# A change to a kernel

A Trainium2 kernel in raw Bass. Each change is traced through the code before it is run; then its result is given, and at the end why.

## The inputs

From the reference program:

~~~python
kernel_name = 'mk_recurrent_d1_jaxref_r4_19575c'
_drawn_inputs = setup_inputs
def setup_inputs(seed: int=0):
    np.random.seed(seed)
    _w = jnp.asarray
    def _L0_attn_setup():
        import jax, jax.numpy as jnp
        import numpy as np
        def soft_clamp(x, lo, hi, sharpness):
            c = (hi + lo) / 2.0
            r = (hi - lo) / 2.0
            xn = (x - c) / (r + 1e-08)
            return jnp.tanh(xn * sharpness) / sharpness * r + c
        key = jax.random.key(seed)
        ks = jax.random.split(key, 7)
        B, L, D, N = (2, 512, 256, 16)
        x = jax.random.normal(ks[0], (B, L, D), dtype=jnp.float32)
        Wdt = jax.random.normal(ks[1], (D, D), dtype=jnp.float32) * 0.02
        bdt = jnp.full((D,), -2.0, dtype=jnp.float32)
        WB = jax.random.normal(ks[2], (N, D), dtype=jnp.float32) * (1.0 / np.sqrt(D))
        WC = jax.random.normal(ks[3], (N, D), dtype=jnp.float32) * (1.0 / np.sqrt(D))
        A_log = jax.random.normal(ks[4], (D, N), dtype=jnp.float32) * 0.1
        Dp = jnp.full((D,), 0.1, dtype=jnp.float32)
        return {'x': x, 'Wdt': Wdt, 'bdt': bdt, 'WB': WB, 'WC': WC, 'A_log': A_log, 'Dp': Dp}
    _L0_attn_in = _L0_attn_setup()
    def _L0_ffn_setup():
        import jax, jax.numpy as jnp
        import numpy as np
        import math
        N_EXP = 8
        TOP_K = 2
        CAPACITY_FACTOR = 1.25
        def _capacity(num_tokens):
            cap = math.floor(TOP_K * CAPACITY_FACTOR * num_tokens / N_EXP)
            cap += cap % 2
            return int(cap)
        key = jax.random.key(seed)
        k1, k2, k3, k4 = jax.random.split(key, 4)
        B, C, d = (4, 256, 256)
        x = jax.random.normal(k1, (B, C, d), dtype=jnp.float32)
        w_g = jax.random.normal(k2, (d, N_EXP), dtype=jnp.float32) * 0.02
        c_fc = jax.random.normal(k3, (N_EXP, d, 4 * d), dtype=jnp.float32) * 0.02
        c_proj = jax.random.normal(k4, (N_EXP, 4 * d, d), dtype=jnp.float32) * 0.02
        return {'x': x, 'w_g': w_g, 'c_fc': c_fc, 'c_proj': c_proj}
    _L0_ffn_in = _L0_ffn_setup()
    _d = {'L0_attn_x': _L0_attn_in['x'], 'L0_attn_Wdt': _L0_attn_in['Wdt'], 'L0_attn_bdt': _L0_attn_in['bdt'], 'L0_attn_WB': _L0_attn_in['WB'], 'L0_attn_WC': _L0_attn_in['WC'], 'L0_attn_A_log': _L0_attn_in['A_log'], 'L0_attn_Dp': _L0_attn_in['Dp'], 'L0_ffn_w_g': _L0_ffn_in['w_g'], 'L0_ffn_c_fc': _L0_ffn_in['c_fc'], 'L0_ffn_c_proj': _L0_ffn_in['c_proj']}
    _x0 = _d['L0_attn_x']
    _d['L0_attn_x'] = jax.random.normal(jax.random.fold_in(jax.random.key(seed), 1), (4, 1024, 256), dtype=_x0.dtype)
    del _x0
    return _d
def setup_inputs(seed=0):
    import zlib
    import numpy as np
    out = dict(_drawn_inputs(seed))
    spreads = {'L0_attn_bdt': (-2.0, 0.6), 'L0_attn_Dp': (0.10000000149011612, 0.6)}
    factors = {'L0_attn_Wdt': 8.0, 'L0_attn_A_log': 8.0}
    for name, (base, spread) in spreads.items():
        noise = np.random.default_rng([zlib.crc32(name.encode()), seed]).standard_normal(out[name].shape)
        drawn = base * np.exp(spread * noise) if base else spread * noise
        out[name] = jnp.asarray(drawn.astype(out[name].dtype))
    for name, factor in factors.items():
        out[name] = (out[name] * factor).astype(out[name].dtype)
    return out
~~~

## The kernel

This version passes the check below. Parts that the changes do not touch are left out, as marked.

~~~python
from contextlib import ExitStack
import concourse.bass as bass
from concourse import mybir
NB, NT, D, NS = 4, 1024, 256, 16
NE, CAP, FF = 8, 1280, 1024
P = 128
DH = D // P
TOK = NB * NT
TILES = TOK // P
CH = NT // P
HALF = 64
NHALF = NT // HALF
BLK = 16
NBLK = NT // BLK
BPB = P // BLK
QUAD = 4
RING = 2 * BLK
SLOTS = NE * CAP
TS = 256
TPE = CAP // TS
PADROWS = 2 * TS
TRASH = SLOTS + PADROWS
XE_ROWS = TRASH + 2 * TOK
YPAD = 2 * BLK
FC = FF // P
CLAMP = 20.0
DT_LO, DT_HI, SHARP = 0.001, 0.1, 0.5
DT_C, DT_R = (DT_HI + DT_LO) / 2, (DT_HI - DT_LO) / 2
WIN = 2 * BLK - 1
NG = NB * DH
CONSTS = 22
def build(nc, x, wdtT, bdt, wb, wc, a_log, dpar, w_g, c_fc, c_proj, out):
    f32, bf16, i32 = mybir.dt.float32, mybir.dt.bfloat16, mybir.dt.int32
    ALU, ACT, AX = mybir.AluOpType, mybir.ActivationFunctionType, mybir.AxisListType
    ctx = ExitStack()
    with ctx:
        def sb(name, shape, dt=f32):
            return ctx.enter_context(nc.sbuf_tensor(name, shape, dt))
        def sem(name):
            return ctx.enter_context(nc.semaphore(name))
        xe = nc.dram_tensor("xe", (XE_ROWS, D), f32, kind="Internal").ap()
        ye = nc.dram_tensor("ye", (SLOTS, D), f32, kind="Internal").ap()
        feed = nc.dram_tensor("feed", (NHALF + 1, P, 2, NB * DH * HALF), f32, kind="Internal").ap()
        dx = nc.dram_tensor("dx", (NT + YPAD, NB, D), f32, kind="Internal").ap()
        ys = nc.dram_tensor("ys", (NT + YPAD, NB, D), f32, kind="Internal").ap()
        ident = sb("ident", [P, P])
        ones = sb("ones", [P, P])
        bsum = sb("bsum", [P, P])
        winmask = sb("winmask", [P, 8])
        zeros = sb("zeros", [P, 2 * D])
        exps = sb("exps", [P, 2])
        neghalf = sb("neghalf", [P, NB])
        pick = sb("pick", [P, BLK, P])
        dtbias = sb("dtbias", [P, 1])
        a16 = sb("a16", [P, DH * NS])
        be = sb("be", [P, NT, 2])
        ccol = sb("ccol", [P, BLK + NT])
        mv = sb("mv", [P, TILES, 2])
        rstd = sb("rstd", [P, TILES])
        wsel = sb("wsel", [P, 2, TILES])
        src_i = sb("src_i", [P, 2, TILES], i32)
        dst_i = sb("dst_i", [P, 2, TILES], i32)
        ARENA = 40704
        arena = sb("arena", [P, ARENA])
        at = [0]
        def take(n):
            at[0] += n
            assert at[0] <= ARENA, at[0]
            return arena[:, at[0] - n:at[0]]
        SD = NB * DH * HALF
        tanhb = take(2 * P * HALF).rearrange("p (f s t) -> p f s t", f=2, t=HALF)
        stage = take(2 * 2 * SD).rearrange("p (f w s) -> p f w s", f=2, w=2)
        da = take(RING * P).rearrange("p (t d) -> p t d", d=P)
        ur = take(RING * P).rearrange("p (t d) -> p t d", d=P)
        hr = take(RING * P).rearrange("p (t d) -> p t d", d=P)
        win = take(BLK * NG * WIN).rearrange("p (t c g) -> p t c g", g=NG, c=WIN)
        xt = take(DH * TS).rearrange("p (k s) -> p k s", k=DH)
        hid = take(FC * TS).rearrange("p (k s) -> p k s", k=FC)
        xrow = take(2 * D).rearrange("p (c d) -> p c d", c=2)
        yrow = take(2 * D).rearrange("p (c d) -> p c d", c=2)
        wf = sb("wf", [P, DH, FF])
        wp = sb("wp", [P, FC, D])
        yx = take(2 * P).rearrange("p (w d) -> p w d", w=2)
        dxt = take(P)
        vv = take(P)
        junk = take(2 * P).rearrange("p (f d) -> p f d", f=2)
        junkq = take(64)
        ac = take(2)
        tr = take(64)
        qv = take(1)
        mx = take(1)
        sv = take(RING * 2).rearrange("p (t w) -> p t w", w=2)
        cs = take(BLK)
        ring_be = take(RING * 2).rearrange("p (t w) -> p t w", w=2)
        at2 = [0]
        def lay(n):
            at2[0] += n
            assert at2[0] <= ARENA, at2[0]
            return arena[:, at2[0] - n:at2[0]]
        xnat = lay(TILES * D).rearrange("p (b i d) -> p b i d", b=NB, i=CH)
        xnT = lay(CH * DH * NB * P).rearrange("p (i k b t) -> p i k b t", i=CH, k=DH, b=NB)
        spl = lay(CH * DH * NB * P).rearrange("p (i k m) -> p i k m", i=CH, k=DH)
        rel = lay(2 * DH * NB * P).rearrange("p (f k m) -> p f k m", f=2, k=DH)
        fst = lay(2 * 2 * 2 * SD).rearrange("p (f h w s) -> p f h w s", f=2, h=2, w=2)
        sq = lay(DH * NB * P).rearrange("p (k m) -> p k m", k=DH)
        sqb = lay(P)
        dsb = lay(P)
        dxn = lay(2 * NB * D).rearrange("p (f b d) -> p f b d", f=2, b=NB)
        wdt_sb = lay(DH * D).rearrange("p (k m) -> p k m", k=DH)
        wb_sb = lay(DH * 32).rearrange("p (k m) -> p k m", k=DH)
        wc_sb = lay(DH * 32).rearrange("p (k m) -> p k m", k=DH)
        wg_sb = lay(DH * NE).rearrange("p (k m) -> p k m", k=DH)
        dpb = lay(D)
        bdt_sb = lay(DH)
        stats = lay(2 * NB * 6).rearrange("p (f b s) -> p f b s", f=2, b=NB)
        vare = lay(CH * NB).rearrange("p (i b) -> p i b", i=CH)
        JT = TILES
        lg = lay(NE * JT).rearrange("p (e j) -> p e j", e=NE)
        lgw = lay(NE * JT).rearrange("p (e j) -> p e j", e=NE)
        iom = lay(NE * JT).rearrange("p (e j) -> p e j", e=NE)
        iom_i = lay(NE * JT).bitcast(i32).rearrange("p (e j) -> p e j", e=NE)
        tmp = lay(NE * JT).rearrange("p (e j) -> p e j", e=NE)
        ohb = lay(NE * 2 * JT).rearrange("p (e k j) -> p e k j", e=NE, k=2)
        ohf = lay(NE * 2 * JT).rearrange("p (e k j) -> p e k j", e=NE, k=2)
        rkt = lay(NE * 2 * JT).rearrange("p (e k j) -> p e k j", e=NE, k=2)
        tot = lay(NE * 2 * JT).rearrange("p (e k j) -> p e k j", e=NE, k=2)
        inc = lay(NE * 2 * JT).rearrange("p (e k j) -> p e k j", e=NE, k=2)
        keepm = lay(NE * 2 * JT).rearrange("p (e k j) -> p e k j", e=NE, k=2)
        lows = lay(P)
        top = lay(2 * JT).rearrange("p (k j) -> p k j", k=2)
        eix = lay(2 * JT).rearrange("p (k j) -> p k j", k=2)
        rank = lay(2 * JT).rearrange("p (k j) -> p k j", k=2)
        keep = lay(2 * JT).rearrange("p (k j) -> p k j", k=2)
        row = lay(2 * JT).rearrange("p (k j) -> p k j", k=2)
        trash = lay(2 * JT).rearrange("p (k j) -> p k j", k=2)
        trash_i = lay(2 * JT).bitcast(i32).rearrange("p (k j) -> p k j", k=2)
        pw = lay(4 * JT).rearrange("p (k j) -> p k j", k=4)
        alog = lay(DH * NS)
        prologue_words = at2[0]
        at3 = [0]
        def end(n):
            at3[0] += n
            assert at3[0] <= ARENA, at3[0]
            return arena[:, at3[0] - n:at3[0]]
        GR = 4
        xl = end(2 * GR * D).rearrange("p (f g d) -> p f g d", f=2, g=GR)
        yl = end(2 * GR * D).rearrange("p (f g d) -> p f g d", f=2, g=GR)
        g0 = end(2 * GR * D).rearrange("p (f g d) -> p f g d", f=2, g=GR)
        g1 = end(2 * GR * D).rearrange("p (f g d) -> p f g d", f=2, g=GR)
        fm = end(2 * GR * D).rearrange("p (f g d) -> p f g d", f=2, g=GR)
        sl = end(2 * GR * D).rearrange("p (f g d) -> p f g d", f=2, g=GR)
        ol = end(2 * GR * D).rearrange("p (f g d) -> p f g d", f=2, g=GR)
        ps = [ctx.enter_context(nc.psum_tensor(f"ps{i}", [P, 512], f32)) for i in range(8)]
        ld_x = [sem(f"ld_x{k}") for k in range(CH)]
        ld_w = sem("ld_w")
        ld_v = sem("ld_v")
# ... lines 157 to 195 left out
        init_win = sem("init_win")
# ... lines 197 to 199 left out
        v_ready = sem("v_ready")
        m_ready = sem("m_ready")
        s_ready = sem("s_ready")
        ac_ready = sem("ac_ready")
        ta_ps = sem("ta_ps")
# ... lines 205 to 241 left out
        for i in range(TPE):
            work += [("up", i, j, 4) for j in range(FC // 2)] + [("turn", i, 0, 4)] + [("down", i, c, 8) for c in range(2)]
        total = sum(w[3] for w in work)
        by_block, n = [[] for _ in range(BPB)], 0
        for w in work:
            by_block[min(BPB - 1, n * BPB // total)].append(w)
            n += w[3]
        block = ctx.enter_context(nc.Block())
        @block.sync
        def _(sp):
            for i in range(CH):
                sp.dma_start(xnat[:, :, i, :], xn_tok[:, :, i, :]).then_inc(ld_x[i], 16)
            sp.dma_start(wdt_sb, wdtT.rearrange("(k p) m -> p k m", p=P)).then_inc(ld_w, 16)
            sp.dma_start(wb_sb, wb.rearrange("(k p) m -> p k m", p=P)).then_inc(ld_w, 16)
            sp.dma_start(wc_sb, wc.rearrange("(k p) m -> p k m", p=P)).then_inc(ld_w, 16)
            sp.dma_start(wg_sb, w_g.rearrange("(k p) m -> p k m", p=P)).then_inc(ld_w, 16)
            sp.dma_start(bdt_sb, bdt.rearrange("(k p) -> p k", p=P), allow_slow_non_contiguous=True).then_inc(ld_v, 16)
            sp.dma_start(alog.rearrange("p (k n) -> p k n", k=DH), a_log.rearrange("(k p) n -> p k n", p=P)).then_inc(ld_v, 16)
            sp.dma_start(dpb, dpar.rearrange("(a d) -> a d", a=1).broadcast_to([P, D])).then_inc(ld_v, 16)
            sp.wait_ge(memz, 1)
            sp.dma_start(xe[0:TRASH, :].rearrange("(r p) d -> p r d", p=P),
                         zeros[:, 0:D].unsqueeze(1).broadcast_to([P, TRASH // P, D])).then_inc(padz, 16)
            for b in range(NB):
                sp.dma_start(dx[0:YPAD, b, :], zeros[0:YPAD, 0:D]).then_inc(padz, 16)
            for i in range(CH):
                sp.wait_ge(dxn_ready, i + 1)
                sp.dma_start(dx_tok[:, i], dxn[:, i % 2]).then_inc(dx_done[i % 2], 16)
            for i in range(CH):
                sp.wait_ge(fst_ready, i + 1)
                for h in range(2):
                    sp.dma_start(feed[2 * i + h], fst[:, i % 2, h, :, :]).then_inc(fst_done[i % 2], 16)
            sp.dma_start(feed[NHALF], fst[:, 1, 1, :, :]).then_inc(fst_done[0], 16)
            sp.wait_ge(fst_done[0], 16 * (CH + 1))
            sp.wait_ge(fst_done[1], 16 * CH)
            for k in range(2):
                sp.wait_ge(dx_done[k], 16 * CH // 2)
            sp.sem_inc(loop_go, 1)
            sp.wait_ge(loop_go, 5)
            sp.sem_inc(y_out, 1)
            sp.sem_inc(ye_out, 1)
            sp.dma_start(stage[:, 0, :, :], feed[0]).then_inc(stage_in, 16)
            sp.dma_start(xrow, xe[0:TS, :].rearrange("(c p) d -> p c d", p=P)).then_inc(xrow_in, 16)
            sp.wait_ge(xt_tp, 1)
            sp.dma_start(xrow, xe[TS:2 * TS, :].rearrange("(c p) d -> p c d", p=P)).then_inc(xrow_in, 16)
            def load_dx(n, at):
                sp.wait_ge(y_done, n + 1)
                sp.dma_start(dxt, dx[at, :, :].rearrange("t b (k d) -> (t b k) d", k=DH)).then_inc(dx_in, 16)
            def store_y(n, at):
                sp.wait_ge(y_sb, n + 2)
                sp.dma_start(ys[at, :, :].rearrange("t b (k d) -> (t b k) d", k=DH), yx[:, 0, :]).then_inc(y_out, 16)
            with sp.Fori(0, CH) as m:
                sp.wait_ge(mm1_ps, m * (TPE * FC // 2) + 1)
                sp.dma_start(wf[:, :, :], c_fc[bass.ds(m, 1), :, :].rearrange("e (k p) f -> p (e k) f", p=P)).then_inc(wf_in, 16)
                sp.wait_ge(mm2_ps, m * (TPE * 2) + 1)
                sp.dma_start(wp[:, :, :], c_proj[bass.ds(m, 1), :, :].rearrange("e (k p) d -> p (e k) d", p=P)).then_inc(wp_in, 16)
                for g in range(BPB):
                    if g % 4 == 0:
                        f = g // 4
                        sp.wait_ge(tanh_done, m * 2 + f + 1)
                        sp.dma_start(stage[:, 1 - f, :, :].rearrange("p w s -> p (w s)"),
                                     feed[bass.ds(m * 2 + f + 1, 1), :, :, :].rearrange("h p w s -> p (h w s)")).then_inc(stage_in, 16)
                    load_dx(m * BPB + g, bass.ds(m * P + g * BLK, BLK))
                    for kind, i, j, _ in by_block[g]:
                        if kind == "turn":
                            sp.wait_ge(xt_tp, m * TPE + i + 2)
                            sp.dma_start(xrow, xe[bass.ds(m * CAP + (i + 2) * TS, TS), :]
                                         .rearrange("(c p) d -> p c d", p=P)).then_inc(xrow_in, 16)
                        if kind == "down" and j == 1:
                            sp.wait_ge(ye_sb, m * TPE + i + 2)
                            sp.dma_start(ye[bass.ds(m * CAP + i * TS, TS), :]
                                         .rearrange("(c p) d -> p c d", p=P), yrow).then_inc(ye_out, 16)
                    store_y(m * BPB + g, bass.ds(m * P + g * BLK, BLK))
            for n in range(NBLK, NBLK + 2):
                load_dx(n, slice(n * BLK, (n + 1) * BLK))
                store_y(n, slice(n * BLK, (n + 1) * BLK))
            sp.wait_ge(tanh_done, NHALF + 1)
            sp.wait_ge(ta_ps, NT // QUAD + 1)
            sp.wait_ge(y_out, 16 * (NBLK + 2) + 1)
            for i in range(CH):
                if i >= 2:
                    sp.wait_ge(o_ready, i - 1)
                sp.dma_start(xl[:, i % 2], xn_tok[:, :, i, :]).then_inc(fin_x[i % 2], 16)
                sp.dma_start(yl[:, i % 2], ys_tok[:, i]).then_inc(fin_y[i % 2], 16)
                if i >= 1:
                    sp.wait_ge(o_ready, i)
                    sp.dma_start(out_tok[:, :, i - 1, :], ol[:, (i - 1) % 2]).then_inc(o_out[(i - 1) % 2], 16)
            sp.wait_ge(o_ready, CH)
            sp.dma_start(out_tok[:, :, CH - 1, :], ol[:, (CH - 1) % 2]).then_inc(o_out[(CH - 1) % 2], 16)
            for k in range(2):
                sp.wait_ge(o_out[k], 16 * CH // 2)
            sp.wait_ge(padz, 16 * (NB + 1))
            sp.wait_ge(ye_out, 16 * NE * TPE + 1)
        @block.gpsimd
        def _(pool):
            g = nc.gpsimd
            n = [0]
            def made(ins):
                n[0] += 1
                ins.then_inc(consts, 1)
            g.memset(zeros[:, :], 0.0).then_inc(memz, 1)
            made(g.memset(ident[:, :], 0.0))
            made(g.memset(ones[:, :], 1.0))
            made(g.memset(pick[:, :, :], 0.0))
            made(g.memset(bsum[:, :], 0.5))
            made(g.memset(winmask[:, :], 1.0))
            made(g.memset(exps[:, 0:1], -1.0))
            made(g.memset(exps[:, 1:2], -0.5))
            made(g.memset(neghalf[:, :], -0.5))
            made(g.memset(dtbias[:, :], -DT_C * SHARP / (DT_R + 1e-8)))
            made(g.memset(lows, 1.0))
            made(g.memset(keepm, 1.0))
            made(g.memset(ccol[:, 0:BLK], 0.0))
            made(g.iota(iom_i, pattern=[[1, NE], [0, JT]], base=-NE, channel_multiplier=0))
            made(g.iota(trash_i, pattern=[[TOK, 2], [P, JT]], base=TRASH, channel_multiplier=1))
            pool.wait_ge(consts, n[0])
            made(g.affine_select(out=ident[:, :], in_=ident[:, :], compare_op=ALU.not_equal, fill=1.0, base=0,
                                 pattern=[[-1, P]], channel_multiplier=1))
            pk = pick[:, :, :].rearrange("p t (g n) -> p t g n", g=NG)
            made(g.affine_select(out=pk, in_=pk, compare_op=ALU.not_equal, fill=1.0, base=0,
                                 pattern=[[-NG, BLK], [-1, NG], [0, NS]], channel_multiplier=1))
            q4 = bsum[:, :].rearrange("p (b c) -> p b c", b=NB)
            made(g.affine_select(out=q4, in_=q4, compare_op=ALU.is_ge, fill=0.0, base=0,
                                 pattern=[[-32, NB], [0, 32]], channel_multiplier=1))
            made(g.affine_select(out=winmask[:, :], in_=winmask[:, :], compare_op=ALU.is_ge, fill=0.0, base=0,
                                 pattern=[[-NS, NG]], channel_multiplier=1))
            made(g.affine_select(out=lows, in_=lows, compare_op=ALU.is_gt, fill=0.0, base=0,
                                 pattern=[[1, P]], channel_multiplier=-1))
            made(g.memset(keepm[:, :, 0, 0:1], 0.0))
            pool.wait_ge(consts, n[0])
            made(g.affine_select(out=q4, in_=q4, compare_op=ALU.is_ge, fill=0.0, base=31,
                                 pattern=[[32, NB], [0, 32]], channel_multiplier=-1))
            made(g.affine_select(out=winmask[:, :], in_=winmask[:, :], compare_op=ALU.is_ge, fill=0.0, base=NS - 1,
                                 pattern=[[NS, NG]], channel_multiplier=-1))
            assert n[0] == CONSTS, n[0]
            rs = rstd[:, :].rearrange("p (b i) -> p b i", b=NB)
            for i in range(CH):
                pool.wait_ge(stat_ready, i + 1)
                g.tensor_tensor(rs[:, :, i], vare[:, i, :], neghalf[:, :], ALU.pow).then_inc(rstd_ready, 1)
            pool.wait_ge(padz, 16 * (NB + 1))
            pool.wait_ge(route_ready, 1)
            pool.wait_ge(xn_ready, CH)
            for b in range(NB):
                for i in range(CH):
                    for k in range(2):
                        g.indirect_dma_start(
                            out=xe, out_offset=bass.IndirectOffsetOnAxis(ap=dst_i[:, k, b * CH + i:b * CH + i + 1], axis=0),
                            in_=xnat[:, b, i, :], in_offset=None,
                            bounds_check=XE_ROWS - 1, oob_is_err=True).then_inc(scat_done, 16)
            pool.wait_ge(scat_done, 16 * 2 * TILES)
            pool.sem_inc(loop_go, 1)
            pool.wait_ge(loop_go, 5)
            g.memset(win, 0.0).then_inc(init_win, 1)
            g.memset(sv, 1.0).then_inc(init_win, 1)
            pool.wait_ge(init_win, 2)
            pool.sem_inc(win_ready, 1)
            pool.sem_inc(s_ready, BLK)
            def scale_of(slot, count):
                pool.wait_ge(m_ready, count)
                g.tensor_tensor(sv[:, slot, :], mx.broadcast_to([P, 2]), exps[:, :], ALU.pow).then_inc(s_ready, 1)
            def windows(half, ccols, count, blk):
                pool.wait_ge(s_ready, count)
                g.tensor_tensor(cs, ccols, sv[:, half * BLK:(half + 1) * BLK, 1], ALU.mult).then_inc(cs_ready, 1)
                pool.wait_ge(cs_ready, blk)
                pool.wait_ge(y_done, blk + 1)
                g.tensor_tensor(win[:, :, BLK - 1, :], cs.unsqueeze(2).broadcast_to([P, BLK, NG]),
                                winmask[:, :].unsqueeze(1).broadcast_to([P, BLK, NG]), ALU.mult).then_inc(win_ready, 1)
            with pool.Fori(0, NT // RING) as r:
                for k in range(RING):
                    scale_of((k - 1) % RING, r * RING + (k + 1 + BLK))
                    if k % BLK == 0:
                        windows(1 - k // BLK, ccol[:, bass.ds(r * RING + k, BLK)], r * RING + (k + 1 + BLK), r * 2 + (k // BLK + 1))
            scale_of(RING - 1, NT + 1 + BLK)
            windows(1, ccol[:, NT:NT + BLK], NT + 1 + BLK, NBLK + 1)
            pool.wait_ge(ye_out, 16 * NE * TPE + 1)
            pool.wait_ge(tanh_done, NHALF + 1)
            pool.wait_ge(ta_ps, NT // QUAD + 1)
            for i in range(CH):
                if i >= 2:
                    pool.wait_ge(f_ready, NB * (i - 1))
                for b in range(NB):
                    for k, to in enumerate((g0, g1)):
                        g.indirect_dma_start(
                            out=to[:, i % 2, b, :], out_offset=None, in_=ye,
                            in_offset=bass.IndirectOffsetOnAxis(ap=src_i[:, k, b * CH + i:b * CH + i + 1], axis=0),
                            bounds_check=SLOTS - 1, oob_is_err=True).then_inc(fin_g[i % 2], 16)
        @block.vector
        def _(dve):
            v = nc.vector
            links = [0]
            def link(ins):
                links[0] += 1
                ins.then_inc(stat_chain, 1)
                dve.wait_ge(stat_chain, links[0])
            mvt = mv[:, :, :].rearrange("p (b i) s -> p b i s", b=NB)
            def statistics(i):
                dve.wait_ge(ld_x[i], 16)
                for b in range(NB):
                    last = v.bn_stats(out=stats[:, i % 2, b, :], in_=xnat[:, b, i, :])
                link(last)
                for b in range(NB):
                    last = v.bn_aggr(out=mvt[:, b, i, :], in_=stats[:, i % 2, b, :])
                link(last)
                v.tensor_scalar(vare[:, i, :], mvt[:, :, i, 1], 1e-5, None, ALU.add).then_inc(stat_ready, 1)
            def normalize(i):
                dve.wait_ge(rstd_ready, i + 1)
                for b in range(NB):
                    j = b * CH + i
                    last = v.tensor_scalar(xnat[:, b, i, :], xnat[:, b, i, :], mv[:, j, 0:1], rstd[:, j:j + 1],
                                           ALU.subtract, ALU.mult)
                last.then_inc(xn_ready, 1)
                dve.wait_ge(xn_ready, i + 1)
                if i >= 2:
                    dve.wait_ge(dx_done[i % 2], 16 * (i // 2))
                v.tensor_tensor(dxn[:, i % 2, :, :], xnat[:, :, i, :], dpb.unsqueeze(1).broadcast_to([P, NB, D]),
                                ALU.mult).then_inc(dxn_ready, 1)
            dve.wait_ge(ld_v, 48)
            statistics(0)
            for i in range(CH):
                if i + 1 < CH:
                    statistics(i + 1)
                normalize(i)
            dve.wait_ge(consts, CONSTS)
            dve.wait_ge(a_exp, 1)
            v.tensor_scalar(a16[:, :], alog, -1.0 / 16.0, None, ALU.mult).then_inc(a_ready, 1)
            for i in range(CH):
                dve.wait_ge(sp_half, i + 1)
                v.tensor_tensor(spl[:, i], spl[:, i], rel[:, i % 2], ALU.add).then_inc(sp_ready, 1)
                dve.wait_ge(bc_ps, i + 1)
                v.tensor_copy(be[:, i * P:(i + 1) * P, 0], ps[4][:, 0:P])
                v.tensor_copy(ccol[:, BLK + i * P:BLK + (i + 1) * P], ps[4][:, P:2 * P]).then_inc(bc_sb, 1)
            hops = [0]
            def hop(ins):
                hops[0] += 1
                ins.then_inc(rt_chain, 1)
                dve.wait_ge(rt_chain, hops[0])
            dve.wait_ge(lg_ps, 1)
            hop(v.tensor_copy(iom, iom_i))
            hop(v.tensor_copy(trash, trash_i))
            hop(v.tensor_copy(lg, ps[6][:, 0:NE * JT].rearrange("p (j e) -> p e j", e=NE)))
            for k in range(2):
                cur = lg if k == 0 else lgw
                hop(v.tensor_reduce(out=top[:, k, :], in_=cur.rearrange("p e j -> p j e"), axis=AX.X, op=ALU.max))
                hop(v.tensor_tensor(tmp, cur, top[:, k, :].unsqueeze(1).broadcast_to([P, NE, JT]), ALU.is_equal))
                hop(v.tensor_tensor(tmp, tmp, iom, ALU.mult))
                hop(v.tensor_reduce(out=eix[:, k, :], in_=tmp.rearrange("p e j -> p j e"), axis=AX.X, op=ALU.min))
                hop(v.tensor_tensor(ohf[:, :, k, :], iom, eix[:, k, :].unsqueeze(1).broadcast_to([P, NE, JT]), ALU.is_equal))
                if k == 0:
                    hop(v.scalar_tensor_tensor(lgw, ohf[:, :, 0, :], -3e38, lg, ALU.mult, ALU.add))
            v.tensor_tensor(pw[:, 0, :], top[:, 1, :], top[:, 0, :], ALU.subtract).then_inc(gap_ready, 1)
            v.tensor_copy(ohb, ohf).then_inc(rt_in, 1)
            dve.wait_ge(gap_exp, 1)
            hop(v.tensor_scalar(pw[:, 1, :], pw[:, 3, :], 1.0, None, ALU.add))
            hop(v.reciprocal(pw[:, 2, :], pw[:, 1, :]))
            hop(v.tensor_tensor(pw[:, 3, :], pw[:, 3, :], pw[:, 2, :], ALU.mult))
            dve.wait_ge(rank_ps, 1)
            kj = "p e k j -> p (e k j)"
            hop(v.tensor_copy(tot, ps[6][:, :].rearrange("p (e k j) -> p e k j", e=NE, k=2)))
            hop(v.tensor_tensor_scan(inc.rearrange(kj), keepm.rearrange(kj), tot.rearrange(kj), 0.0, ALU.mult, ALU.add))
            hop(v.tensor_tensor(inc, inc, tot, ALU.subtract))
            hop(v.tensor_tensor(inc, inc, ps[7][:, :].rearrange("p (e k j) -> p e k j", e=NE, k=2), ALU.add))
            hop(v.tensor_tensor(inc, inc, ohf, ALU.mult))
            hop(v.tensor_reduce(out=rank, in_=inc.rearrange("p e k j -> p k j e"), axis=AX.X, op=ALU.add))
            hop(v.tensor_scalar(keep, rank, float(CAP), None, ALU.is_lt))
            hop(v.tensor_scalar(row, eix, float(NE), float(CAP), ALU.add, ALU.mult))
            hop(v.tensor_tensor(row, row, rank, ALU.add))
            hop(v.tensor_tensor(rank, row, keep, ALU.mult))
            hop(v.tensor_copy(src_i[:, :, :], rank))
            hop(v.tensor_tensor(row, row, trash, ALU.subtract))
            hop(v.tensor_tensor(row, row, keep, ALU.mult))
            hop(v.tensor_tensor(row, row, trash, ALU.add))
            v.tensor_copy(dst_i[:, :, :], row)
            v.tensor_tensor(wsel[:, :, :], pw[:, 2:4, :], keep, ALU.mult).then_inc(route_ready, 1)
            for i in range(CH):
                dve.wait_ge(th_ready, i + 1)
                if i >= 2:
                    dve.wait_ge(fst_done[i % 2], 32 * (i // 2))
                for h in range(2):
                    to = fst[:, i % 2, h, 0, :].rearrange("p (b k t) -> p k b t", b=NB, k=DH)
                    tv = spl[:, i].rearrange("p k (b h t) -> p h k b t", b=NB, h=2)[:, h]
                    for k in range(DH):
                        last = v.tensor_scalar(to[:, k], tv[:, k], DT_R / SHARP, DT_C, ALU.mult, ALU.add)
                last.then_inc(dt_ready, 1)
                dve.wait_ge(dt_ready, i + 1)
                if i >= 1:
                    dve.wait_ge(sq_ready, i)
                for h in range(2):
                    dtv = fst[:, i % 2, h, 0, :].rearrange("p (b k t) -> p k b t", b=NB, k=DH)
                    to = fst[:, i % 2, h, 1, :].rearrange("p (t b k) -> p k b t", b=NB, k=DH)
                    xv = xnT[:, i].rearrange("p k b (h t) -> p h k b t", h=2)[:, h]
                    for k in range(DH):
                        last = v.tensor_tensor(to[:, k], dtv[:, k], xv[:, k], ALU.mult)
                last.then_inc(fst_ready, 1)
                v.tensor_tensor(sqb, be[:, i * P:(i + 1) * P, 0], be[:, i * P:(i + 1) * P, 0], ALU.mult).then_inc(sqb_ready, 1)
                dve.wait_ge(e_ps, i + 1)
                v.tensor_copy(dsb, ps[5][:, P:2 * P]).then_inc(e_chain, 1)
                dve.wait_ge(e_chain, i + 1)
                v.scalar_tensor_tensor(be[:, i * P:(i + 1) * P, 1], ps[5][:, 0:P], 1.0 / CLAMP ** 2, dsb,
                                       ALU.mult, ALU.mult).then_inc(e_used, 1)
            dve.wait_ge(e_used, CH)
            dve.wait_ge(route_ready, 1)
            dve.sem_inc(loop_go, 1)
            dve.wait_ge(loop_go, 5)
            for s_, c_ in ((T_ready, BLK), (v_ready, BLK), (ac_ready, BLK), (m_ready, BLK), (h_ready, BLK), (q_ready, BLK)):
                dve.sem_inc(s_, c_)
            v.memset(hr, 0.0).then_inc(h_ready, 1)
            v.memset(qv, 1.0).then_inc(q_ready, 1)
            svb = lambda slot: sv[:, slot, :].unsqueeze(2).broadcast_to([P, 2, 32])
            tr2 = tr.rearrange("p (w c) -> p w c", w=2)
            with dve.Fori(0, NT // RING) as r:
                for k in range(RING):
                    before = (k - 1) % RING
                    now = r * RING + (k + 1 + BLK)
                    dve.wait_ge(h_ready, now)
                    if k % QUAD == 0:
                        dve.wait_ge(exp_done, r * (RING // QUAD) + (k // QUAD + 3))
                    v.tensor_tensor(vv, hr[:, before, :], da[:, k, :], ALU.mult).then_inc(v_ready, 1)
                    dve.wait_ge(q_ready, now)
                    v.tensor_scalar(mx, qv, 1.0, None, ALU.max).then_inc(m_ready, 1)
                    dve.wait_ge(v_ready, now)
                    if k % QUAD == 0:
                        dve.wait_ge(u_done, r * (RING // QUAD) + (k // QUAD + 2))
                    v.tensor_tensor_reduce(out=junk[:, 0, :], in0=vv, in1=ur[:, k, :], scale=2.0, scalar=0.0,
                                           op0=ALU.mult, op1=ALU.add, accum_out=ac[:, 1:2])
                    v.tensor_tensor_reduce(out=junk[:, 1, :], in0=vv, in1=vv, scale=1.0, scalar=0.0,
                                           op0=ALU.mult, op1=ALU.add, accum_out=ac[:, 0:1]).then_inc(ac_ready, 1)
                    dve.wait_ge(ac_ready, now)
                    v.transpose(tr, ac.unsqueeze(2).broadcast_to([P, 2, 32])).then_inc(T_ready, 1)
                    dve.wait_ge(s_ready, now)
                    if k % BLK == 0:
                        dve.wait_ge(y_done, r * 2 + (k // BLK + 2))
                        dve.wait_ge(be_stage, r * 2 + (k // BLK + 1))
                    v.scalar_tensor_tensor(hr[:, k, :], vv, sv[:, before, 1:2], ur[:, k, :], ALU.mult, ALU.add)\
                        .then_inc(h_ready, 1)
                    dve.wait_ge(T_ready, now)
                    v.tensor_tensor_reduce(out=junkq.rearrange("p (w c) -> p w c", w=2), in0=tr2, in1=svb(before),
                                           scale=1.0 / CLAMP ** 2, scalar=ring_be[:, k, 1:2],
                                           op0=ALU.mult, op1=ALU.add, accum_out=qv).then_inc(q_ready, 1)
            dve.wait_ge(q_ready, NT + 1 + BLK)
            v.tensor_scalar(mx, qv, 1.0, None, ALU.max).then_inc(m_ready, 1)
            def last_product(i):
                f = i % 2
                dve.wait_ge(silu_done, i + 1)
                dve.wait_ge(fin_x[f], 16 * (i // 2 + 1))
                dve.wait_ge(fin_y[f], 16 * (i // 2 + 1))
                v.tensor_tensor(sl[:, f], sl[:, f], yl[:, f], ALU.mult).then_inc(f_mul, 1)
                dve.wait_ge(f_mul, i + 1)
                if i >= 2:
                    dve.wait_ge(o_out[f], 16 * (i // 2))
                v.tensor_tensor(ol[:, f], sl[:, f], xl[:, f], ALU.add).then_inc(o_ready, 1)
            for i in range(CH):
                f = i % 2
                dve.wait_ge(fin_g[f], 16 * 2 * NB * (i // 2 + 1))
                if i >= 2:
                    dve.wait_ge(silu_done, i - 1)
                for b in range(NB):
                    v.tensor_scalar(fm[:, f, b, :], g0[:, f, b, :], wsel[:, 0, b * CH + i:b * CH + i + 1], None,
                                    ALU.mult).then_inc(f_half, 1)
                for b in range(NB):
                    dve.wait_ge(f_half, NB * i + b + 1)
                    v.scalar_tensor_tensor(fm[:, f, b, :], g1[:, f, b, :], wsel[:, 1, b * CH + i:b * CH + i + 1],
                                           fm[:, f, b, :], ALU.mult, ALU.add).then_inc(f_ready, 1)
                if i >= 1:
                    last_product(i - 1)
            last_product(CH - 1)
        @block.scalar
        def _(act):
            a = nc.scalar
            links = [0]
            def link(ins):
                links[0] += 1
                ins.then_inc(act_chain, 1)
                act.wait_ge(act_chain, links[0])
            act.wait_ge(ld_v, 48)
            act.wait_ge(consts, CONSTS)
            a.activation(alog, alog, ACT.Tanh, scale=0.1).then_inc(a_tanh, 1)
            act.wait_ge(a_tanh, 1)
            a.activation(alog, alog, ACT.Exp, scale=10.0).then_inc(a_exp, 1)
            a.preload_act_table_set("natural_log_exp_and_others")
            for i in range(CH):
                act.wait_ge(xt_ps, i + 1)
                for k in range(DH):
                    last = a.activation(xnT[:, i, k].rearrange("p b t -> p (b t)"), ps[k][:, :], ACT.Copy)
                last.then_inc(xt_sb, 1)
                act.wait_ge(z_ps, i + 1)
                if i >= 2:
                    act.wait_ge(sp_ready, i - 1)
                for k in range(DH):
                    a.activation(rel[:, i % 2, k, :], ps[2 + k][:, :], ACT.Relu, bias=bdt_sb[:, k:k + 1])
                    last = a.activation(spl[:, i, k, :], ps[2 + k][:, :], ACT.Abs, bias=bdt_sb[:, k:k + 1])
                last.then_inc(z_used, 1)
                act.wait_ge(z_used, i + 1)
                link(a.activation(spl[:, i], spl[:, i], ACT.Exp, scale=-1.0))
                a.activation(spl[:, i], spl[:, i], ACT.Ln, bias=1.0).then_inc(sp_half, 1)
            act.wait_ge(gap_ready, 1)
            a.activation(pw[:, 3, :], pw[:, 0, :], ACT.Exp).then_inc(gap_exp, 1)
            for i in range(CH):
                act.wait_ge(sp_ready, i + 1)
                a.activation(spl[:, i], spl[:, i], ACT.Tanh, bias=dtbias[:, :], scale=SHARP / (DT_R + 1e-8)).then_inc(th_ready, 1)
            for i in range(CH):
                act.wait_ge(fst_ready, i + 1)
                if i >= 1:
                    act.wait_ge(e_ps, i)
                for h in range(2):
                    for b in range(NB):
                        last = a.activation(sq.rearrange("p k (b h t) -> p h b k t", b=NB, h=2)[:, h, b],
                                            fst[:, i % 2, h, 1, :].rearrange("p (t b k) -> p b k t", b=NB, k=DH)[:, b],
                                            ACT.Square)
                last.then_inc(sq_ready, 1)
            act.wait_ge(sq_ready, CH)
            act.sem_inc(loop_go, 1)
            act.wait_ge(loop_go, 5)
            act.sem_inc(exp_done, 2)
            act.sem_inc(u_done, 1)
            act.sem_inc(gelu_done, 2)
            act.sem_inc(ye_sb, 1)
            def tanh_ops(f, first, count):
                src = stage[:, f, 0, :].rearrange("p (b k t) -> p b k t", b=NB, k=DH)
                dst = tanhb[:, f, :, :].rearrange("p (b k n) t -> p b k n t", b=NB, k=DH)
                for c in range(first, first + count):
                    k, n_ = divmod(c, NS)
                    last = a.activation(dst[:, :, k, n_, :], src[:, :, k, :], ACT.Tanh, scale=a16[:, c:c + 1])
                return last
            act.wait_ge(a_ready, 1)
            act.wait_ge(stage_in, 16)
            tanh_ops(0, 0, DH * NS).then_inc(tanh_done, 1)
            act.wait_ge(x0_ps, 1)
            a.activation(yx[:, 1, :], ps[3][:, P:2 * P], ACT.Copy).then_inc(y_sb, 1)
            act.wait_ge(xt_tp, 1)
            a.activation(xt.rearrange("p k s -> p (k s)"), ps[6][:, :], ACT.Copy).then_inc(xt_in, 1)
            def y_out_of_psum(n):
                act.wait_ge(y_done, n + 2)
                act.wait_ge(y_out, n * 16 + 1)
                a.activation(yx.rearrange("p w d -> p (w d)"), ps[3][:, 0:2 * P], ACT.Copy).then_inc(y_sb, 1)
# ... lines 675 to 722 left out
        def _(pe):
            t = nc.tensor
            pe.wait_ge(consts, CONSTS)
            pe.wait_ge(ld_w, 64)
            for i in range(CH):
# ... lines 728 to 778 left out
            def turn_rows(n):
                for k in range(DH):
                    for c in range(2):
                        last = t.transpose(ps[6][:, k * TS + c * P:k * TS + (c + 1) * P], xrow[:, c, k * P:(k + 1) * P], ident[:, :])
                return last
            pe.wait_ge(xrow_in, 16)
            turn_rows(0).then_inc(xt_tp, 1)
            def turn_inputs(f, block_):
                c = block_ * P
                return t.transpose(ps[3][:, P:2 * P], stage[:, f, 1, c:c + P], ident[:, :])
            pe.wait_ge(stage_in, 16)
            turn_inputs(0, 0).then_inc(x0_ps, 1)
            def output(n, count):
                pe.wait_ge(win_ready, n + 1)
                pe.wait_ge(h_ready, count)
                pe.wait_ge(dx_in, (n + 1) * 16)
                pe.wait_ge(y_sb, n + 1)
            def output_products(half, following):
                if following is not None:
                    turn_inputs(*following)
                t.matmul(ps[3][:, 0:P], ident[:, :], dxt, start=True, stop=False)
                for j in range(BLK):
                    last = t.matmul(ps[3][:, 0:P], win[:, j, BLK - 1 - j:2 * BLK - 1 - j, :].rearrange("p c g -> p (c g)"), hr[:, half * BLK + j, :],
                                    start=False, stop=j == BLK - 1)
                last.then_inc(y_done, 1)
# ... lines 804 to 856 left out
def kernel(**inputs):
# ... lines 858 to 861 left out
    def state_columns(w):
        wt = _np.transpose(w)
        return _np.ascontiguousarray(_np.concatenate([wt] * DH, axis=1))
# ... lines 865 to 878 left out
    for name, a in laid.items():
        a = _np.ascontiguousarray(a)
        arrays[f"in_{name}"] = a
        args.append(nc.dram_tensor(f"in_{name}", a.shape, _mybir.dt.from_np(a.dtype), kind="ExternalInput").ap())
    out = nc.dram_tensor("out_0", (NB, NT, D), _mybir.dt.float32, kind="ExternalOutput").ap()
# ... lines 884 to 887 left out
~~~

## The check

Each version is built for the chip and then run in the instruction-level simulator with its race detector on. The run must end, and the outputs must be finite and agree with the reference within bounds. A version can fail by a data race, a semaphore race, a deadlock, NaN or inf, wrong values, a read of memory that it has not written, or a refusal by the build. The simulator fills memory that was never written with NaN and refuses most reads of bytes that still belong to an earlier tile.

## Change 1, to the kernel above

~~~diff
--- before.py
+++ after.py
@@ -28,7 +28,7 @@
 DT_C, DT_R = (DT_HI + DT_LO) / 2, (DT_HI - DT_LO) / 2
 WIN = 2 * BLK - 1
 NG = NB * DH
-CONSTS = 22
+CONSTS = 20
 def build(nc, x, wdtT, bdt, wb, wc, a_log, dpar, w_g, c_fc, c_proj, out):
     f32, bf16, i32 = mybir.dt.float32, mybir.dt.bfloat16, mybir.dt.int32
     ALU, ACT, AX = mybir.AluOpType, mybir.ActivationFunctionType, mybir.AxisListType
@@ -48,7 +48,6 @@
         bsum = sb("bsum", [P, P])
         winmask = sb("winmask", [P, 8])
         zeros = sb("zeros", [P, 2 * D])
-        exps = sb("exps", [P, 2])
         neghalf = sb("neghalf", [P, NB])
         pick = sb("pick", [P, BLK, P])
         dtbias = sb("dtbias", [P, 1])
@@ -344,8 +343,6 @@
             made(g.memset(pick[:, :, :], 0.0))
             made(g.memset(bsum[:, :], 0.5))
             made(g.memset(winmask[:, :], 1.0))
-            made(g.memset(exps[:, 0:1], -1.0))
-            made(g.memset(exps[:, 1:2], -0.5))
             made(g.memset(neghalf[:, :], -0.5))
             made(g.memset(dtbias[:, :], -DT_C * SHARP / (DT_R + 1e-8)))
             made(g.memset(lows, 1.0))
@@ -397,7 +394,7 @@
             pool.sem_inc(s_ready, BLK)
             def scale_of(slot, count):
                 pool.wait_ge(m_ready, count)
-                g.tensor_tensor(sv[:, slot, :], mx.broadcast_to([P, 2]), exps[:, :], ALU.pow).then_inc(s_ready, 1)
+                g.tensor_tensor(sv[:, slot, 1:2], mx, neghalf[:, 0:1], ALU.pow).then_inc(s_ready, 1)
             def windows(half, ccols, count, blk):
                 pool.wait_ge(s_ready, count)
                 g.tensor_tensor(cs, ccols, sv[:, half * BLK:(half + 1) * BLK, 1], ALU.mult).then_inc(cs_ready, 1)
@@ -564,6 +561,8 @@
                                            op0=ALU.mult, op1=ALU.add, accum_out=ac[:, 1:2])
                     v.tensor_tensor_reduce(out=junk[:, 1, :], in0=vv, in1=vv, scale=1.0, scalar=0.0,
                                            op0=ALU.mult, op1=ALU.add, accum_out=ac[:, 0:1]).then_inc(ac_ready, 1)
+                    dve.wait_ge(m_ready, now)
+                    v.reciprocal(sv[:, before, 0:1], mx)
                     dve.wait_ge(ac_ready, now)
                     v.transpose(tr, ac.unsqueeze(2).broadcast_to([P, 2, 32])).then_inc(T_ready, 1)
                     dve.wait_ge(s_ready, now)
~~~

### Trace

1. The hunks, in order.
   - `CONSTS` goes from 22 to 20.
   - The SBUF tensor `exps` [P, 2] is dropped.
   - Two counted memsets of `exps` on gpsimd go.
   - `scale_of` now writes only `sv[:, slot, 1:2]` from `mx` and `neghalf[:, 0:1]`, still incrementing `s_ready`.
   - The vector loop gains `dve.wait_ge(m_ready, now)` and `v.reciprocal(sv[:, before, 0:1], mx)`, with no increment, between the second `tensor_tensor_reduce` and the wait on `ac_ready`.

2. Does the count agree? First group of `made` calls before: ident, ones, pick, bsum, winmask, exps twice, neghalf, dtbias, lows, keepm, ccol, two iotas = 14. Second: ident, pk, q4, winmask, lows, keepm = 6, giving 20. Third: q4, winmask = 22. Without the two it is 20, and `assert n[0] == CONSTS` holds. Other waits use `CONSTS` or `n[0]`. No printed use of `exps` remains. This closes.

3. Are the operands of the new pow legal? `mx` is `take(1)`, [P,1]; `neghalf[:, 0:1]` is [P,1] f32 holding -0.5; the output is [P,1]. The prologue already runs `tensor_tensor(..., neghalf, ALU.pow)` on gpsimd. `neghalf` lies outside the arena, so overlays never overwrite it. Its memset is waited for by `pool.wait_ge(consts, n[0])`. Closed.

4. Who reads `sv[:, slot, 0]`? In the vector loop, `in1=svb(before)` reads both columns of `sv[:, before, :]`. Column 1 is also read by `hr` and, on gpsimd, by `windows`. Before the change both columns came from gpsimd and `dve.wait_ge(s_ready, now)` covered them. Now column 0 comes from the DVE itself.

5. Is the write of column 0 ordered with the later read? The sequence on the vector queue per trip is: reciprocal (no increment), wait `ac_ready`, `transpose` with `T_ready`, wait `s_ready`, `scalar_tensor_tensor` to `hr` with `h_ready`, wait `T_ready` at `now`, then the reduce that reads `svb(before)`. The wait on `T_ready` needs completion of the transpose, issued after the reciprocal on the same engine. The Trainium skill says VectorE is a strict FIFO, and warns that a same-engine read-after-write needs a semaphore or one intervening op. Here two ops intervene and a later op's completion is waited for. In the first trip, k=0, r=0, `T_ready` reaches BLK+1=17 only from that transpose; in the last, 1040. The printed code leans on the same form: the first `tensor_tensor_reduce` writes `ac[:, 1:2]` without an increment, and the second's `ac_ready` covers both before the transpose reads `ac`. Ordered.

6. Does the reciprocal's read of `mx` follow its write? `v.tensor_scalar(mx, ...)` increments `m_ready`; the new wait at `now` = r*32+k+17 asks for that increment: the seed is BLK=16, so trip 0 gives 17. Closed, and no deadlock since the producer precedes it on the same queue.

7. Is the next write of `mx` ordered after both readers? Next trip: wait `q_ready`, whose reduce comes after the waits on `s_ready` (gpsimd read done) and `T_ready` (reciprocal done). Closed.

8. Does the reciprocal overwrite `sv[:, before, 0]` while an earlier reader uses it? Slot `before` was last read on column 0 by the reduce 32 trips earlier, whose `q_ready` has been waited for. Gpsimd's `windows` reads only column 1, stride 2. The gpsimd write touches column 1 of the same slot, disjoint four bytes from column 0, so concurrency there shares no bytes. The memset of `sv` to 1.0 precedes: `win_ready` and `s_ready` seed come after `init_win` reaches 2. Is the first reciprocal, to slot 31 at r=0, ordered after that memset?

9. The DVE passes `loop_go` 5, as does gpsimd, and gpsimd then memsets `win` and `sv`. In trip 0 the DVE waits on `h_ready`, `exp_done`, `q_ready`, `v_ready`, `u_done`, `m_ready`: `h_ready` and `q_ready` are its own, and `exp_done` and `u_done` come from the scalar engine, whose tail is left out. Before, its first touch of `sv` followed `wait_ge(s_ready, 17)`, which only follows the memset. Now the write precedes that wait. Does any printed line make trip 0 wait for gpsimd? `dve.wait_ge(y_done, ...)` comes after. `exp_done` for k=0 needs 3, with 2 seeded, so one scalar increment; that depends on tanh and `ta` work, none visible as tied to `init_win` or `win_ready`.

10. So the reciprocal of trip 0 and `g.memset(sv, 1.0)` write the same bytes of slot 31 column 0, unordered. The `win` memset is 16*8*31=3968 elements, while scalar runs 32 tanh activations, so timing favours the memset, but no semaphore shows it. A race detector judges by ordering.

11. Final scalar: after the loop `scale_of(31)` writes column 1 only; nothing reads column 0. Values match otherwise, since mx≥1.

12. Forecast: the write-write race on `sv` at the first trip comes first; everything else is ordered.

Verdict before the run: it fails with a data race (chance of passing: 23 in 100).

### Result

The version failed with a data race.

~~~text
RaceCondition: Single-core race (core 0)
WRITE(arena) without proper synchronization with prior op WRITE(arena) which is Pool instruction #100, but this WRITE is only synchronized with Pool instructions through #34.
Prior Instruction I-638 :  PL Memset out=[dt.float32@arena_set+39172:[[40704, 128], [1, 64]]] mode=Const constant=1065353216  update:S[init_win]++1
Current Instruction I-1458 : DVE Reciprocal wait:S[m_ready]>=R[DVE_tmp_1440] out=[dt.float32@arena_set+39234:[[40704, 128], [1, 1]]] in=[dt.float32@arena_set+39171:[[40704, 128], [1, 1]]] 
~~~

## Trying a fix

Steps 9 and 10 found it: I-638, Pool instruction #100, is `g.memset(sv, 1.0)`; I-1458 is the DVE reciprocal, whose `m_ready` wait leaves Pool covered only through #34. The DVE must see `init_win` at 2 before its loop, which covers every slot.

~~~diff
--- before.py
+++ after.py
@@ -543,4 +543,5 @@
             v.memset(hr, 0.0).then_inc(h_ready, 1)
             v.memset(qv, 1.0).then_inc(q_ready, 1)
+            dve.wait_ge(init_win, 2)
             svb = lambda slot: sv[:, slot, :].unsqueeze(2).broadcast_to([P, 2, 32])
             tr2 = tr.rearrange("p (w c) -> p w c", w=2)
~~~

Both gpsimd memsets increment `init_win`, so a count of 2 puts the fill of `sv` before the first reciprocal. They depend only on `loop_go`, which the DVE has already raised, so no deadlock follows. The transpose's `T_ready` still covers the reciprocal before the reduce. The remaining risk is concurrent gpsimd access to column 1, strided in `windows`: its bytes are disjoint from column 0, so a pass is expected if the detector judges exact bytes. Chance of passing: 88 in 100.

The patched version passed the check.

The run confirms that ordering the loop after both memsets cures the race; the patched version was not run on a chip. It gives up the overlap of trip 0's first vector operations, from `vv` to the two reduces, with Pool's memsets; the wait could stand just before the reciprocal in trip 0. The change stays whole. That the detector judges exact bytes fits the pass, but no run tested it alone.

## Why change 1 failed

The rule is that a wait does not order what stands above it on its queue. In the passing kernel Pool wrote the slots itself, and the DVE first touched `sv` below `dve.wait_ge(s_ready, now)`, whose count includes `pool.sem_inc(s_ready, BLK)`, raised after both memsets. The added reciprocal stands above that wait.

On a chip, engines synchronize only through semaphores, so a late memset could overwrite the first reciprocal with 1.0. In trip 0 `v.memset(qv, 1.0)` makes `mx` the maximum of 1.0 and 1.0, so the reciprocal is 1.0 too. Every later reciprocal stands below trip 0's `s_ready` wait and is ordered after the memset. The two writes are unordered, but by the printed code they leave the same value in either order. The patch orders them and changes no value.

The trace in hindsight. The forecast was right, by the right cause: steps 8 to 10 put the question, found no wait and named slot 31 column 0, the bytes of the message.

Step 8's "The memset of `sv` to 1.0 precedes" holds for Pool's later accesses and for what the DVE does below its `s_ready` wait, but not for the first reciprocal; the step leaves that as an open question, and step 9 finds no wait that orders it. Step 10 is unsupported in "16*8*31=3968 elements, while scalar runs 32 tanh activations, so timing favours the memset": the product is right, but the trace gives no times for either side, and the forecast does not need them.

Step 9 rested on the scalar engine's left-out lines for `exp_done` and `u_done`; the message settles that they carry no order after the memset. The patched version adds only the `init_win` wait and passes, which fits steps 5 to 7 on `mx` and the transpose.

To carry over. When a write moves to another engine, check that the new writer's first write is ordered after the buffer's initializing memset; a wait that stood before the old reader does not protect a write placed above it.
